# A change to a kernel

A Trainium2 kernel in raw Bass. Each change is traced through the code before it is run; then its result is given, and at the end why.

## The inputs

From the reference program:

~~~python
kernel_name = 'mk_decoder_preln_d1_seqx_r4_ae3bd0'
~~~

The reference program's inputs, by name, type and shape:

~~~text
x: float32 [8, 256, 256]
ctx_1024: float32 [8, 77, 256]
mask_BxSxS2_bk1: bool [8, 256, 77]
L0_attn_W_q: float32 [256, 256]
L0_attn_W_k: float32 [256, 256]
L0_attn_W_v: float32 [256, 256]
L0_attn_W_o: float32 [256, 256]
L0_xattn_W_Q: float32 [256, 1024]
L0_xattn_W_K: float32 [256, 1024]
L0_xattn_W_V: float32 [256, 1024]
L0_xattn_W_O: float32 [1024, 256]
L0_ffn_W_fc: float32 [1024, 256]
L0_ffn_b_fc: float32 [1024]
L0_ffn_A_fc: float32 [16, 256]
L0_ffn_B_fc: float32 [1024, 16]
L0_ffn_W_proj: float32 [256, 1024]
L0_ffn_b_proj: float32 [256]
L0_ffn_A_proj: float32 [16, 1024]
L0_ffn_B_proj: float32 [256, 16]
~~~

## The kernel

This version passes the check below. Parts that the changes do not touch are left out, as marked.

~~~python
from contextlib import ExitStack
import numpy as np
import concourse.bass as bass
from concourse import mybir
P = 128
F32 = mybir.dt.float32
F32R = mybir.dt.float32r
BF16 = mybir.dt.bfloat16
U8 = mybir.dt.uint8
ALU = mybir.AluOpType
ACT = mybir.ActivationFunctionType
AX_X = mybir.AxisListType.X
RMAX = bass.bass_isa.ReduceOp.max
EPS = 1e-5
QMAX = 127.0
ROUND = 12582912.0
NEG = -float(2.0 ** 100)
LORA_SCALE = 2.0
def decoder_layer(nc, x, ctxT, mask, wqT, wkT, wvT, woT, wQ, wK, wV, wO, wfcT, bfc, Afc, BfcT,
                  wpjT, bpj, Apj, BpjT, cos, sin, out):
    NB, T, D = x.shape
    QT = T // P
    KD = D // P
    H = 16
    DH = D // H
    HH = H // 2
    HI = DH // 2
    S2 = mask.shape[2]
    XD = wQ.shape[1]
    XM = XD // P
    DX = XD // H
    R = Afc.shape[0]
    F = wfcT.shape[1]
    FM = F // P
    PAIR = 2 * S2
    W = 256
    STK = 3 * DH
    SX = STK + 2
    SCALE = float(DH) ** -0.5
    XSCALE = float(DX) ** -0.5
    with ExitStack() as ctx:
        def sb(name, shape, dt=F32):
            return ctx.enter_context(nc.sbuf_tensor(name, shape, dt))
        def sem(name):
            return ctx.enter_context(nc.semaphore(name))
        bank = ctx.enter_context(nc.psum_tensor("banks", [P, 8, 512], F32))
# ... lines 47 to 52 left out
        sin_t = sb("sin_t", [P, T])
        bfc_t = sb("bfc_t", [P, FM])
# ... lines 55 to 66 stand in the diff
        st_a = sb("st_a", [P, QT, 6])
# ... lines 68 to 71 left out
        rot = sb("rot", [P, 2, 2, T])
# ... lines 73 to 80 left out
        probs = sb("probs", [P, 8, 3 * P])
# ... lines 82 to 87 left out
        x2 = sb("x2", [P, QT, D])
        st_b = sb("st_b", [P, QT, 6])
# ... lines 90 to 99 stand in the diff
        mask_bf = sb("mask_bf", [P, QT, 2, S2], BF16)
# ... lines 101 to 104 left out
        LOAD = KD * XD
        work = sb("work", [P, max(2 * LOAD, 4 * T + 16 * S2 + 3 * QT * D)])
# ... lines 107 to 112 left out
        x2b, xn_b, y = (work[:, o + j * QT * D:o + (j + 1) * QT * D].rearrange("p (q d) -> p q d", q=QT)
                        for j in range(3))
# ... lines 115 to 131 stand in the diff
        rot_dram = nc.dram_tensor("rot_dram", [2, 2, 2, P, T], F32, kind="Internal").ap()
# ... lines 133 to 144 stand in the diff
        xaT_ps, xaT_hi, xaT_lo = sem("xaT_ps"), sem("xaT_hi"), sem("xaT_lo")
        qk_ps, v_ps, v_ok = sem("qk_ps"), sem("v_ps"), sem("v_ok")
        trig, rot_ok, rot_hi, rot_lo = sem("trig"), sem("rot_ok"), sem("rot_hi"), sem("rot_lo")
        rot_st, stack_ld, shift_ld = sem("rot_st"), sem("stack_ld"), sem("shift_ld")
        s_ps, s_max = sem("s_ps"), sem("s_max")
        m_split, mT_ps, mT_ok = sem("m_split"), sem("mT_ps"), sem("mT_ok")
        st_ps, p_ok, pv_ps, causal_ok = sem("st_ps"), sem("p_ok"), sem("pv_ps"), sem("causal_ok")
        u_ok, ut_ps, rca_ok, att_ok = sem("u_ok"), sem("ut_ps"), sem("rca_ok"), sem("att_ok")
        atT_ps, att_hi, att_lo = sem("atT_ps"), sem("att_hi"), sem("att_lo")
        lna_ve, lnb_ve = sem("lna_ve"), sem("lnb_ve")
        o_ps, x1_ok = sem("o_ps"), sem("x1_ok")
        lnb_st, lnb_mv, lnb_rs, xn_b_ok = sem("lnb_st"), sem("lnb_mv"), sem("lnb_rs"), sem("xn_b_ok")
# ... lines 157 to 168 left out
        def elements(first, step):
            def run(eng):
# ... lines 171 to 176 left out
                step(NB - 1, NB - 2, None, None)
# ... lines 178 to 199 stand in the diff
            return w.rearrange("(k p) n -> p k n", p=P)
        @block.sync
        def _(sp):
# ... lines 203 to 213 stand in the diff
                sp.dma_start(x_in[:], x[n].rearrange("(q p) d -> p q d", p=P)).then_inc(x_ld, 16)
            def store_rotated(n):
                sp.wait_ge(stack_ld, 16 * STACK_DMAS * n)
                sp.sem_inc(waited_sp, 1)
                for w in range(2):
                    for piece, done in ((0, rot_hi), (1, rot_lo)):
                        sp.wait_ge(done, 2 * n + w + 1)
                        sp.sem_inc(waited_sp, 1)
                        sp.dma_start(rot_dram[w, piece].rearrange("j x t -> x j t"),
                                     rot_s[piece][:, w].bitcast(F32)).then_inc(rot_st, 16)
            def stacks(n, half):
# ... lines 225 to 227 left out
                if not (isinstance(n, int) and n == 0):
                    sp.wait_ge(st_ps, HH * (n - 1) + HH // 2 * (half + 1))
                    sp.sem_inc(waited_sp, 1)
                part = slice(half * HH // 2, (half + 1) * HH // 2)
                for w, (stack, pieces, one) in enumerate(((q_stack, 0, 2 * DH), (k_stack, DH, 0))):
                    rows = rot_dram[w].rearrange("c j (i g p) t -> p (c j i) g t", g=HH, p=2)
                    for p in range(2):
                        at = 64 * p + pieces
                        sp.dma_start(stack[at:at + 2 * DH, part, :].bitcast(F32),
                                     rows[p, :, part]).then_inc(stack_ld, 16)
                        at = 64 * p + one
                        sp.dma_start(stack[at:at + DH, part, :].bitcast(F32),
# ... lines 240 to 246 stand in the diff
                sp.dma_start(mask_u8[:], mask[b].rearrange("(q p) s -> p q s", p=P)).then_inc(mask_ld, 16)
                sp.wait_ge(s2_ps, 4 * b)
                sp.sem_inc(waited_sp, 1)
                for piece in range(2):
                    for p in range(2):
                        dst = k2[piece][64 * p:64 * p + DX, 0:XM * PAIR].bitcast(F32)
                        sp.dma_start(
                            dst.rearrange("p (m a s) -> p m a s", a=2, s=S2)[:, :, p, :],
                            k2_dram[piece, 64 * p:64 * p + DX].rearrange("p m (b s) -> p m b s", s=S2)[:, :, b, :]
# ... lines 256 to 272 stand in the diff
                    store_rotated(n)
# ... lines 274 to 291 left out
        def _(pool):
# ... lines 293 to 304 left out
            pool.memset(v_aug[:, :, :, DH:DH + 1], 1.0).then_inc(const_ok, 1)
# ... lines 306 to 345 stand in the diff
                    pool.wait_ge(ut_ps, a - 1)
                pool.tensor_tensor(rot[:, w, 0, :], tcos[:, 0, :], tsin[:, 1, :], ALU.subtract)
                pool.tensor_tensor(rot[:, w, 1, :], tcos[:, 1, :], tsin[:, 0, :], ALU.add).then_inc(rot_ok, 1)
                pool.wait_ge(rot_hi, 2 * a + w + 1)
                pool.wait_ge(rot_ok, 2 * a + w + 1)
                if w == 0 and not (isinstance(a, int) and a == 0):
                    pool.wait_ge(rot_st, 16 * 4 * a)
                pool.tensor_tensor(rot_s[1][:, w], rot[:, w], rot_s[0][:, w].bitcast(F32),
                                   ALU.subtract).then_inc(rot_lo, 1)
# ... lines 355 to 371 left out
            def residual_bias(b):
                pool.wait_ge(x2_ok, b + 1)
                pool.wait_ge(y_ok, b)
                for q in range(QT):
                    last = pool.tensor_tensor(x2b[:, q, :], x2[:, q, :], bpj_t[:], ALU.add)
# ... lines 377 to 390 stand in the diff
                    rotate(n, 0)
# ... lines 392 to 402 left out
                if A:
                    causal(a, 2)
# ... lines 405 to 417 stand in the diff
                    pool.wait_ge(y_ok, b + 1)
# ... lines 419 to 422 left out
        def _(pe):
# ... lines 424 to 427 left out
            def both(pr, *index):
# ... lines 429 to 435 stand in the diff
                        pe.wait_ge(kx_lo, n - 3)
                    for k in range(KD):
                        mm = product(bank[:, 3 + n % 4, 0:HS], both(wk2, slice(None), k, slice(m * P, m * P + P)),
                                     both(ctx_s, slice(None), k, slice(half * HS, (half + 1) * HS)),
                                     k == 0, k == KD - 1)
# ... lines 441 to 447 stand in the diff
                    n = 2 * t + half
                    if n >= 4:
                        pe.wait_ge(vx_ok, n - 3)
                    for k in range(KD):
                        mm = product(bank[0:rows, 3 + n % 4, :], both(ctx_s, slice(None), k, slice(t * P, t * P + rows)),
                                     both(wq2, slice(None), k, slice(half * 512, (half + 1) * 512)),
                                     k == 0, k == KD - 1)
# ... lines 455 to 473 stand in the diff
                    pe.wait_ge(trig, 2)
# ... lines 475 to 498 left out
            def scores(a, g, rotated):
# ... lines 500 to 513 left out
                for q in (1, 0):
                    for p in range(2):
                        rows = slice(64 * p, 64 * p + STK)
# ... lines 517 to 526 left out
            def shifted(a, g):
# ... lines 528 to 532 left out
                for k in (1, 0):
                    for p in range(2):
                        rows = slice(64 * p, 64 * p + SX)
# ... lines 536 to 538 left out
            def weigh(a, g):
# ... lines 540 to 544 left out
                dst = halves(2)[:, g % 2, :]
# ... lines 546 to 564 left out
                mm.then_inc(atT_ps, 1)
# ... lines 566 to 571 stand in the diff
                                     both(wo, slice(None), k), k == 0, k == KD - 1)
# ... lines 573 to 580 left out
            def queries(b, g):
                if g == 0:
# ... lines 583 to 588 stand in the diff
                        mm = product(halves(3 + g)[:, c, :], both(wq2, slice(None), k, slice(m * P, (m + 1) * P)),
                                     both(xbT, slice(None), k), k == 0, k == KD - 1)
                mm.then_inc(q2_ps, 1)
            def scores2(b, g):
# ... lines 593 to 598 left out
                for c in range(2):
                    m = 2 * g + c
                    dst = halves(3 + c)
# ... lines 602 to 630 left out
                mm.then_inc(c2_ps, 1)
# ... lines 632 to 637 stand in the diff
# ... lines 638 to 643 left out
            def hidden(b, g):
                if g == 0:
# ... lines 646 to 651 stand in the diff
                        mm = product(halves(3 + g)[:, c, :], both(wfc, slice(None), k, slice(m * P, (m + 1) * P)),
                                     both(xbT, slice(None), k), k == 0, k == KD - 1)
# ... lines 654 to 659 stand in the diff
# ... lines 660 to 664 left out
# ... lines 665 to 675 stand in the diff
                A, B, N, M = (e is not None for e in (a, b, n, m))
                if A:
                    rotated = n + 1 if N else a + 1
                if B:
# ... lines 680 to 686 left out
# ... lines 687 to 708 stand in the diff
# ... lines 709 to 741 left out
                if B:
# ... lines 743 to 748 stand in the diff
# ... lines 749 to 754 left out
                if A:
# ... lines 756 to 763 stand in the diff
# ... lines 764 to 783 left out
# ... lines 784 to 821 stand in the diff
# ... lines 822 to 829 left out
            def rotated(a, w):
                act.wait_ge(rot_ok, 2 * a + w + 1)
                if w == 0 and not (isinstance(a, int) and a == 0):
                    act.wait_ge(rot_st, 16 * 4 * a)
                copy(rot_s[0][:, w], rot[:, w], rot_hi)
# ... lines 835 to 838 left out
            def exponentials(a, g, rotated):
                act.wait_ge(st_ps, HH * a + g + 1)
                if g < 4:
                    if g == 0:
# ... lines 843 to 850 stand in the diff
                n = 2 * g % 8
                act.activation(probs[:, n:n + 2, :], bank[:, bk:bk + 2, P:4 * P], ACT.Exp,
                               scale=SCALE).then_inc(p_ok, 1)
            def unnormalised(a, c, rotated):
# ... lines 855 to 862 stand in the diff
                copy(attn_s[0].rearrange("p k t -> p (k t)"), bank[:, 0, :], att_hi)
# ... lines 864 to 900 left out
# ... lines 901 to 914 stand in the diff
                if A:
                    turned = n + 1 if N else a + 1
                if B:
# ... lines 918 to 934 left out
# ... lines 935 to 966 stand in the diff
# ... lines 967 to 987 left out
# ... lines 988 to 1024 stand in the diff
# ... lines 1025 to 1034 left out
                dve.tensor_scalar(rs[:], mv[:, :, 1:2], EPS, None, ALU.add).then_inc(ve_ok, 1)
            def norm(src, xn, mv, rs, sems, n):
# ... lines 1037 to 1056 left out
            def rotary(a, w):
                dve.wait_ge(qk_ps, 2 * a + w + 1)
                if w == 0:
                    if isinstance(a, int) and a == 0:
# ... lines 1061 to 1066 stand in the diff
                    dve.wait_ge(rot_ok, 2 * a + w)
                for dst, table in ((tcos, cos_t), (tsin, sin_t)):
                    last = dve.tensor_tensor(dst, halves(2 - w),
                                             table[:].rearrange("p t -> p () t").broadcast_to([P, 2, T]), ALU.mult)
                last.then_inc(trig, 1)
            def maxima(a, h):
# ... lines 1073 to 1076 left out
                dve.tensor_reduce(mneg[:, :, h % 2, h // 2], bank[:, h % 3, 0:3 * P].rearrange("p (c n) -> p c n", n=P),
                                  AX_X, ALU.max, negate=True).then_inc(s_max, 1)
# ... lines 1079 to 1099 left out
            def residual_a(a):
# ... lines 1101 to 1103 left out
                dve.tensor_tensor(x1[:], halves(0), x_res[:], ALU.add).then_inc(x1_ok, 1)
# ... lines 1105 to 1111 left out
            def statistics_b(b, n):
                dve.wait_ge(x1_ok if n == 0 else x2_ok, b + 1)
                statistics(x1 if n == 0 else x2, st_b, mv_b, rs_b, sems_b, lnb_ve, 2 * b + n)
            def norm_b(b, n):
                dve.wait_ge(xbT_ps, 2 * b + n)
                norm(x1 if n == 0 else x2, xn_b, mv_b, rs_b, sems_b, 2 * b + n)
            def xbT_part(b, n):
                dve.wait_ge(xbT_hi, 2 * b + n + 1)
                low(xbT[1][:].rearrange("p k t -> p (k t)"), bank[:, 7 * n, :],
# ... lines 1121 to 1124 left out
            def softmax2(b, g):
# ... lines 1126 to 1129 left out
                dve.tensor_reduce(mx2[:, r], ps, AX_X, ALU.max).then_inc(mx2_ok, 1)
# ... lines 1131 to 1146 left out
            def residual_b(b):
                dve.wait_ge(o2_ps, 4 * b + 4)
                dve.wait_ge(x2b_ok, b)
                dve.tensor_tensor(x2[:], halves(7), x1[:], ALU.add).then_inc(x2_ok, 1)
# ... lines 1151 to 1153 left out
            def result(b):
# ... lines 1155 to 1157 left out
                dve.tensor_tensor(y, halves(7), x2b, ALU.add).then_inc(y_ok, 1)
            def first():
                statistics_a(0)
# ... lines 1161 to 1173 stand in the diff
                A, B, N, M = (e is not None for e in (a, b, n, m))
                if B:
# ... lines 1176 to 1180 left out
                    mask_bias(b)
# ... lines 1182 to 1198 stand in the diff
                    softmax2(b, 1)
# ... lines 1200 to 1204 left out
                if A:
# ... lines 1206 to 1212 stand in the diff
# ... lines 1213 to 1245 left out
                if B:
                    residual_b(b)
                    statistics_b(b, 1)
# ... lines 1249 to 1264 stand in the diff
                if B:
# ... lines 1266 to 1270 left out
                if A:
# ... lines 1272 to 1279 stand in the diff
                    norm_b(a, 0)
# ... lines 1281 to 1289 left out
def rotary_tables(tokens, head_width, repeat):
    half = head_width // 2
    theta = np.float32(10000.0) ** (np.float32(-2.0) * np.arange(half, dtype=np.float32) / np.float32(head_width))
    angles = np.arange(tokens, dtype=np.float32)[None, :] * theta.astype(np.float32)[:, None]
    rows = [np.repeat(f(angles).astype(np.float32), repeat, axis=0) for f in (np.cos, np.sin)]
    return rows
def kernel(x, ctx_1024, mask_BxSxS2_bk1, L0_attn_W_q, L0_attn_W_k, L0_attn_W_v, L0_attn_W_o, L0_xattn_W_Q,
# ... lines 1297 to 1321 left out
    for name in IN_ORDER:
        a = np.ascontiguousarray(laid[name])
        arrays[f"in_{name}"] = a
        args.append(nc.dram_tensor(f"in_{name}", a.shape, mybir.dt.from_np(a.dtype), kind="ExternalInput").ap())
# ... lines 1326 to 1329 left out
~~~

## The check

Each version is built for the chip and then run in the instruction-level simulator with its race detector on. The run must end, and the outputs must be finite and agree with the reference within bounds. A version can fail by a data race, a semaphore race, a deadlock, NaN or inf, wrong values, a read of memory that it has not written, or a refusal by the build. The simulator fills memory that was never written with NaN and refuses most reads of bytes that still belong to an earlier tile.

## Change 1, to the kernel above

~~~diff
--- before.py
+++ after.py
@@ -55,12 +55,15 @@
         bpj_t = sb("bpj_t", [P, D])
         def pair(name, shape):
             return sb(name + "_hi", shape, F32R), sb(name + "_lo", shape, F32R)
-        wqkv = pair("wqkv", [P, KD, 3 * D])
-        wo = pair("wo", [P, KD, D])
-        wq2 = pair("wq2", [P, KD, XD])
-        wo2 = pair("wo2", [P, XM, D])
-        wfc = pair("wfc", [P, KD, F])
-        wpj = pair("wpj", [P, FM, D])
+        KW = (XM - 1) * PAIR + W
+        low_shapes = {"wqkv": [P, KD, 3 * D], "wo": [P, KD, D], "wq2": [P, KD, XD], "wo2": [P, XM, D],
+                      "wfc": [P, KD, F], "wpj": [P, FM, D], "q2": [P, XM, T], "k2": [P, KW]}
+        with ExitStack() as before:
+            raws = {name: before.enter_context(nc.sbuf_tensor(name + "_raw", [P, int(np.prod(shape[1:]))], F32))
+                    for name, shape in low_shapes.items()}
+        lows = {name: sb(name + "_lo", shape, F32R) for name, shape in low_shapes.items()}
+        wqkv, wo, wq2, wo2, wfc, wpj, q2, k2 = ((sb(name + "_hi", shape, F32R), lows[name])
+                                                for name, shape in low_shapes.items())
         x_in = sb("x_in", [P, QT, D])
         x_res = sb("x_res", [P, QT, D])
         xn_a = sb("xn_a", [P, QT, D])
@@ -90,10 +93,7 @@
         mv_b = sb("mv_b", [P, QT, 2])
         rs_b = sb("rs_b", [P, QT, 1])
         xbT = pair("xbT", [P, KD, T])
-        q2 = pair("q2", [P, XM, T])
         hid = q2
-        KW = (XM - 1) * PAIR + W
-        k2 = pair("k2", [P, KW])
         v2w = sb("v2", [P, XD])
         v2 = v2w[0:S2]
         mask_u8 = sb("mask_u8", [P, QT, S2], U8)
@@ -115,17 +115,21 @@
         NS = NB * S2
         HS = NS // 2
         VT = -(-NS // P)
-        raw = [work[:, 0:LOAD], work[:, LOAD:2 * LOAD]]
         wk2 = [v[:].rearrange("p m t -> p (m t)").rearrange("p (k n) -> p k n", k=KD) for v in q2]
         ctx_s = [v[:, 0:KD * NS].rearrange("p (k n) -> p k n", k=KD) for v in k2]
-        KG = KD * F // NS
-        k_stage = [[v[:].rearrange("p k n -> p (k n)")[:, 0:KG * NS].rearrange("p (m n) -> p m n", n=NS) for v in pr]
-                   for pr in (wfc, wpj, wo2)]
-        lora_b = probs[0:R].rearrange("p a b -> p (a b)")[:, 0:F]
-        v_stage = [v2w[:], rot[:].rearrange("p a b t -> p (a b t)")] + [
-            probs[:].rearrange("p a b -> p (a b)")[:, r * XD:(r + 1) * XD] for r in (1, 2)]
-        VR = len(v_stage)
-        wmax = sb("wmax", [P, 2])
+        k_slots = []
+        for m in range(3):
+            k_slots.append([work[:, (2 * m + c) * NS:(2 * m + c + 1) * NS].bitcast(F32R) for c in range(2)])
+        for m in range(3):
+            k_slots.append([v[:].rearrange("p k n -> p (k n)")[:, m * NS:(m + 1) * NS] for v in wo2])
+        for m in range(2):
+            k_slots.append([probs[:].rearrange("p a b -> p (a b)")[:, (2 * m + c) * NS:(2 * m + c + 1) * NS].bitcast(F32R)
+                            for c in range(2)])
+        K_GROUP = [0, 0, 0, 1, 1, 1, 2, 2]
+        K_STORES = [16 * 2 * K_GROUP.count(g) for g in range(3)]
+        v_stage = [work[:, t * XD:(t + 1) * XD] for t in range(4)] + [v2w[:]]
+        lora_b, lora_a = (raws["q2"][0:R, r * F:(r + 1) * F] for r in range(2))
+        wmax = sb("wmax", [P, 2, 2])
         wscale = sb("wscale", [P, 2])
         winv = sb("winv", [P, 2])
         k2_dram = nc.dram_tensor("k2_dram", [2, P, XM, NS], F32, kind="Internal").ap()
@@ -133,12 +137,15 @@
         v2_dram = nc.dram_tensor("v2_dram", [NS, XD], F32, kind="Internal").ap()
         block = ctx.enter_context(nc.Block())
         const_ld, const_ok, k2_zero = sem("const_ld"), sem("const_ok"), sem("k2_zero")
-        raw_ld = [sem(f"raw{r}_ld") for r in range(2)] + [sem(f"raw{r}_reld") for r in range(2)]
-        w_hi, w_lo = sem("w_hi"), sem("w_lo")
-        kx_ps, kx_hi, kx_lo, kx_st = sem("kx_ps"), sem("kx_hi"), sem("kx_lo"), sem("kx_st")
-        vx_ps, vx_ok, vx_st = sem("vx_ps"), sem("vx_ok"), [sem(f"vx_st{r}") for r in range(VR)]
-        lora_up_ld, lora_down_ld, lora_ps = sem("lora_up_ld"), sem("lora_down_ld"), sem("lora_ps")
-        wmax_ok, wmax_all, wstep = sem("wmax_ok"), sem("wmax_all"), sem("wstep")
+        weights = ("qkv", "ctx", "wk", "wv", "wo", "fc", "pj", "wo2", "wq")
+        w_ld = [sem(f"{w}_ld") for w in weights]
+        w_hi = [sem(f"{w}_hi") for w in weights]
+        w_lo = [sem(f"{w}_lo") for w in weights]
+        kx_ps, kx_hi, kx_lo, kx_st = sem("kx_ps"), sem("kx_hi"), sem("kx_lo"), [sem(f"kx_st{g}") for g in range(3)]
+        vx_ps, vx_ok, vx_st = sem("vx_ps"), sem("vx_ok"), sem("vx_st")
+        lora_ld, lora_rows_ld, up_ps, down_ps, lora_add = sem("lora_ld"), sem("lora_rows_ld"), sem("up_ps"), sem("down_ps"), sem("lora_add")
+        wmax_ok, wmax_all = sem("wmax_ok"), sem("wmax_all")
+        wstep = [sem("fc_step"), sem("pj_step")]
         waited_sp, waited_dve, waited_pool = sem("waited_sp"), sem("waited_dve"), sem("waited_pool")
         x_ld, xres_ld = sem("x_ld"), sem("xres_ld")
         lna_st, lna_mv, lna_rs, xn_a_ok = sem("lna_st"), sem("lna_mv"), sem("lna_rs"), sem("xn_a_ok")
@@ -178,22 +185,17 @@
                 step(None, NB - 1, None, None)
             return run
         STACK_DMAS = 16
-        QKV_W, WK_W, CTX_W, WV_W, WO_W, WO2_W, FC_W, WQ_W, PJ_W = range(9)
-        K_GROUPS = [(g, min(KG, XM - g)) for g in range(0, XM, KG)]
+        QKV_W, CTX_W, WK_W, WV_W, WO_W, FC_W, PJ_W, WO2_W, WQ_W = range(9)
         split_to = [[v[:].rearrange("p k n -> p (k n)") for v in wqkv],
-                    [v.rearrange("p k n -> p (k n)") for v in wk2],
-                    [v[:, 0:KD * NS] for v in k2]] + [
-                    [v[:].rearrange("p k n -> p (k n)") for v in pr] for pr in (wq2, wo, wo2, wfc, wq2, wpj)]
-        raw_of = [raw[k % 2][:, 0:split_to[k][0].shape[1]] for k in range(9)]
-        V_STORES = [16 * len(range(r, VT, VR)) for r in range(VR)]
+                    [v[:, 0:KD * NS] for v in k2],
+                    [v.rearrange("p k n -> p (k n)") for v in wk2]] + [
+                    [v[:].rearrange("p k n -> p (k n)") for v in pr] for pr in (wq2, wo, wfc, wpj, wo2, wq2)]
+        raw_of = [raws[name][:, 0:pieces[1].shape[1]] for name, pieces in
+                  zip(("wqkv", "k2", "q2", "wq2", "wo", "wfc", "wpj", "wo2", "wq2"), split_to)]
         RAW_DMAS = [3, 1, 1, 1, 1, 1, 1, 1, 1]
-        raw_sem = [raw_ld[k] if k < 2 else raw_ld[2 + k % 2] for k in range(9)]
-        raw_count = [16 * RAW_DMAS[k] if k < 2 else 16 * (k // 2) for k in range(9)]
         def load_raw(eng, k, *views):
-            if k >= 2:
-                eng.wait_ge(w_lo, k - 1)
             for dst, src in views:
-                eng.dma_start(dst, src).then_inc(raw_sem[k], 16)
+                eng.dma_start(dst, src).then_inc(w_ld[k], 16)
         def tiles(k, n):
             return raw_of[k].rearrange("p (k n) -> p k n", n=n)
         def rows(w):
@@ -203,11 +205,27 @@
             sp.dma_start(x_in[:], x[0].rearrange("(q p) d -> p q d", p=P)).then_inc(x_ld, 16)
             load_raw(sp, QKV_W, *[(tiles(QKV_W, 3 * D)[:, :, j * D:(j + 1) * D], rows(w))
                               for j, w in enumerate((wqT, wkT, wvT))])
-            load_raw(sp, WK_W, (tiles(WK_W, XD), rows(wK)))
             sp.dma_start(cos_t[:], cos).then_inc(const_ld, 16)
             sp.dma_start(sin_t[:], sin).then_inc(const_ld, 16)
+            load_raw(sp, CTX_W, (tiles(CTX_W, NS), rows(ctxT)))
+            load_raw(sp, WK_W, (tiles(WK_W, XD), rows(wK)))
+            load_raw(sp, WV_W, (tiles(WV_W, XD), rows(wV)))
+            load_raw(sp, WO_W, (tiles(WO_W, D), rows(woT)))
+            load_raw(sp, FC_W, (tiles(FC_W, F), rows(wfcT)))
+            load_raw(sp, PJ_W, (tiles(PJ_W, D), rows(wpjT)))
             sp.dma_start(bfc_t[:], bfc).then_inc(const_ld, 16)
             sp.dma_start(bpj_t[:], bpj.broadcast_to([P, D])).then_inc(const_ld, 16)
+            sp.dma_start(x2[0:R, 0, :], Afc).then_inc(lora_ld, 16)
+            sp.dma_start(x2[0:R, 1, :], BpjT).then_inc(lora_ld, 16)
+            def store_keys(m):
+                sp.wait_ge(kx_lo, 2 * m + 2)
+                for piece in range(2):
+                    sp.dma_start(k2_dram[piece, :, m, :], k_slots[m][piece].bitcast(F32)).then_inc(kx_st[K_GROUP[m]], 16)
+            def later_weights():
+                sp.wait_ge(kx_st[1], K_STORES[1])
+                load_raw(sp, WO2_W, (tiles(WO2_W, D), rows(wO)))
+                sp.wait_ge(vx_ps, 2 * VT)
+                load_raw(sp, WQ_W, (tiles(WQ_W, XD), rows(wQ)))
             def load_x(n):
                 sp.wait_ge(xn_a_ok, n)
                 sp.sem_inc(waited_sp, 1)
@@ -240,7 +258,8 @@
                                      rows[p, 0:DH, part]).then_inc(stack_ld, 16)
             def context(b):
                 if isinstance(b, int) and b == 0:
-                    sp.wait_ge(kx_st, 16 * 2 * len(K_GROUPS))
+                    for g in range(3):
+                        sp.wait_ge(kx_st[g], K_STORES[g])
                     sp.wait_ge(k2_zero, 1)
                 sp.wait_ge(mask_ok, b)
                 sp.sem_inc(waited_sp, 1)
@@ -256,17 +275,20 @@
                         ).then_inc(k2_ld, 16)
             def context_values(b):
                 if isinstance(b, int) and b == 0:
-                    for r in range(VR):
-                        sp.wait_ge(vx_st[r], V_STORES[r])
-                    sp.wait_ge(lora_ps, 2)
+                    sp.wait_ge(vx_st, 16 * VT)
                 sp.wait_ge(c2_ps, 4 * b)
                 sp.sem_inc(waited_sp, 1)
                 sp.dma_start(v2, v2_dram.rearrange("(b s) n -> b s n", s=S2)[b]).then_inc(v2_ld, 16)
             def first():
                 load_x(1)
                 store_rotated(0)
+                for m in range(3):
+                    store_keys(m)
                 stacks(0, 0)
                 stacks(0, 1)
+                for m in range(3, XM):
+                    store_keys(m)
+                later_weights()
                 store_rotated(1)
             def step(a, b, n, m):
                 if n is not None and b is not None:
@@ -306,40 +328,24 @@
             pool.memset(k_stack[:].bitcast(F32), 1.0).then_inc(const_ok, 1)
             def quantiser(n):
                 pool.wait_ge(wmax_ok, n + 1)
-                pool.partition_all_reduce(wmax[:, 1:2], wmax[:, 0:1], P, RMAX).then_inc(wmax_all, 1)
-                pool.wait_ge(wstep, 6 * n + 1)
-            def start_b():
-                def store_keys(c):
-                    m, count = K_GROUPS[c]
-                    pool.wait_ge(kx_lo, 2 * (m + count))
-                    for piece in range(2):
-                        pool.dma_start(k2_dram[piece, :, m:m + count, :],
-                                       k_stage[c][piece][:, 0:count].bitcast(F32)).then_inc(kx_st, 16)
-                def store_values(t):
-                    rows_t = min(P, NS - t * P)
-                    pool.wait_ge(vx_ok, 2 * t + 2)
-                    pool.dma_start(v2_dram[t * P:t * P + rows_t, :], v_stage[t % VR][0:rows_t]).then_inc(vx_st[t % VR], 16)
-                load_raw(pool, WO_W, (tiles(WO_W, D), rows(woT)))
-                pool.dma_start(x2[0:R, 0, :], Afc).then_inc(lora_up_ld, 16)
-                pool.dma_start(lora_b, BfcT).then_inc(lora_up_ld, 16)
-                load_raw(pool, WO2_W, (tiles(WO2_W, D), rows(wO)))
-                load_raw(pool, FC_W, (tiles(FC_W, F), rows(wfcT)))
-                store_keys(0)
-                store_values(0)
-                quantiser(0)
-                store_values(1)
-                for c in range(1, len(K_GROUPS)):
-                    store_keys(c)
-                for t in range(2, VT):
-                    store_values(t)
+                pool.partition_all_reduce(wmax[:, n, 1:2], wmax[:, n, 0:1], P, RMAX).then_inc(wmax_all, 1)
+            def lora_rows():
+                pool.wait_ge(kx_ps, 2 * XM)
+                pool.dma_start(lora_b, BfcT).then_inc(lora_rows_ld, 16)
+                pool.dma_start(lora_a, Apj).then_inc(lora_rows_ld, 16)
+            def store_values(t):
+                rows_t = min(P, NS - t * P)
+                pool.wait_ge(vx_ok, 2 * t + 2)
+                pool.dma_start(v2_dram[t * P:t * P + rows_t, :], v_stage[t][0:rows_t]).then_inc(vx_st, 16)
+            def clear_keys():
+                pool.wait_ge(vx_ps, 2 * VT)
                 for v in k2:
                     last = pool.memset(v[:].bitcast(F32), 0.0)
                 last.then_inc(k2_zero, 1)
-                pool.dma_start(x2[0:R, 1, :], BpjT).then_inc(lora_down_ld, 16)
-                pool.wait_ge(vx_st[0], V_STORES[0])
-                pool.dma_start(v2[0:R, :], Apj).then_inc(lora_down_ld, 16)
-                load_raw(pool, WQ_W, (tiles(WQ_W, XD), rows(wQ)))
-                load_raw(pool, PJ_W, (tiles(PJ_W, D), rows(wpjT)))
+            def split_lo(k):
+                pool.wait_ge(w_hi[k], 1)
+                pool.tensor_tensor(split_to[k][1], raw_of[k], split_to[k][0].bitcast(F32),
+                                   ALU.subtract).then_inc(w_lo[k], 1)
             def rotate(a, w):
                 pool.wait_ge(trig, 2 * a + w + 1)
                 if w == 0 and not (isinstance(a, int) and a < 2):
@@ -377,14 +383,17 @@
                 last.then_inc(x2b_ok, 1)
             def first():
                 inverse_deviation(rs_a, lna_ve, lna_rs, 0)
-                load_raw(pool, CTX_W, (tiles(CTX_W, NS), rows(ctxT)))
-                load_raw(pool, WV_W, (tiles(WV_W, XD), rows(wV)))
                 rotate(0, 0)
                 rotate(0, 1)
                 inverse_deviation(rs_a, lna_ve, lna_rs, 1)
+                quantiser(0)
+                lora_rows()
+                quantiser(1)
                 rotate(1, 0)
                 rotate(1, 1)
-                start_b()
+                for t in range(VT):
+                    store_values(t)
+                clear_keys()
             def step(a, b, n, m):
                 A, B, N, M = (e is not None for e in (a, b, n, m))
                 if B and N:
@@ -405,13 +414,15 @@
                     causal(a, 3)
                 if M:
                     inverse_deviation(rs_a, lna_ve, lna_rs, m)
+                if A and not B:
+                    split_lo(FC_W)
                 if A:
                     for g in range(4, HH):
                         causal(a, g)
                 if B:
                     residual_bias(b)
                 if A and not B:
-                    quantiser(1)
+                    split_lo(PJ_W)
                 if A:
                     inverse_deviation(rs_b, lnb_ve, lnb_rs, 2 * a)
                 if B:
@@ -429,7 +440,8 @@
                 return [v[index] for v in pr]
             def keys(m):
                 if m == 0:
-                    pe.wait_ge(w_lo, CTX_W + 1)
+                    pe.wait_ge(w_lo[CTX_W], 1)
+                    pe.wait_ge(w_lo[WK_W], 1)
                 for half in range(2):
                     n = 2 * m + half
                     if n >= 4:
@@ -441,7 +453,7 @@
                     mm.then_inc(kx_ps, 1)
             def values2(t):
                 if t == 0:
-                    pe.wait_ge(w_lo, WV_W + 1)
+                    pe.wait_ge(w_lo[WV_W], 1)
                     pe.wait_ge(kx_lo, 2 * XM)
                 rows = min(P, NS - t * P)
                 for half in range(2):
@@ -455,19 +467,20 @@
                     mm.then_inc(vx_ps, 1)
             def lora_up():
                 pe.wait_ge(vx_ok, 2 * VT)
-                pe.wait_ge(lora_up_ld, 16 * 2)
-                for k in range(KD):
-                    for half in range(2):
-                        mm = pe.matmul(bank[:, 3 + 2 * k + half, :], x2[0:R, 0, k * P:(k + 1) * P],
-                                       lora_b[:, half * 512:(half + 1) * 512], start=True, stop=True)
-                mm.then_inc(lora_ps, 1)
+                pe.wait_ge(lora_ld, 16 * 2)
+                pe.wait_ge(lora_rows_ld, 16 * 2)
+                for c in range(4):
+                    k, half = divmod(c, 2)
+                    pe.matmul(bank[:, 3 + c, :], x2[0:R, 0, k * P:(k + 1) * P], lora_b[:, half * 512:(half + 1) * 512],
+                              start=True, stop=True).then_inc(up_ps, 1)
             def lora_down():
-                pe.wait_ge(lora_down_ld, 16 * 2)
-                pe.wait_ge(wstep, 6)
-                for m in range(FM):
-                    mm = pe.matmul(bank[:, 3 + m // 2, (m % 2) * D:(m % 2 + 1) * D], v2[0:R, m * P:(m + 1) * P],
-                                   x2[0:R, 1, :], start=True, stop=True)
-                mm.then_inc(lora_ps, 1)
+                for c in range(4):
+                    pe.wait_ge(lora_add, c + 1)
+                    for j in range(2):
+                        m = 2 * c + j
+                        mm = pe.matmul(bank[:, 3 + c, j * D:(j + 1) * D], lora_a[:, m * P:(m + 1) * P], x2[0:R, 1, :],
+                                       start=True, stop=True)
+                    mm.then_inc(down_ps, 1)
             def transpose_a(a):
                 pe.wait_ge(xn_a_ok, a + 1)
                 if isinstance(a, int) and a == 1:
@@ -566,6 +579,8 @@
             def output_a(a):
                 pe.wait_ge(att_hi, a + 1)
                 pe.wait_ge(att_lo, a + 1)
+                if isinstance(a, int) and a == 0:
+                    pe.wait_ge(w_lo[WO_W], 1)
                 for q in range(QT):
                     for k in range(KD):
                         mm = product(halves(0)[:, q, :], both(attn_s, slice(None), k, slice(q * P, (q + 1) * P)),
@@ -583,6 +598,8 @@
                     pe.wait_ge(xbT_hi, 2 * b + 1)
                     pe.wait_ge(xbT_lo, 2 * b + 1)
                     pe.wait_ge(gl_ok, 4 * b)
+                    if isinstance(b, int) and b == 0:
+                        pe.wait_ge(w_lo[WQ_W], 1)
                 for c in range(2):
                     m = 2 * g + c
                     for k in range(KD):
@@ -632,6 +649,8 @@
             def output2(b, g):
                 if g == 0:
                     pe.wait_ge(y_ok, b)
+                    if isinstance(b, int) and b == 0:
+                        pe.wait_ge(w_lo[WO2_W], 1)
                 pe.wait_ge(c2_hi, 4 * b + g + 1)
                 pe.wait_ge(c2_lo, 4 * b + g + 1)
                 for c in range(2):
@@ -646,6 +665,8 @@
                     pe.wait_ge(xbT_hi, 2 * b + 2)
                     pe.wait_ge(xbT_lo, 2 * b + 2)
                     pe.wait_ge(c2_lo, 4 * b + 4)
+                    if isinstance(b, int) and b == 0:
+                        pe.wait_ge(w_lo[FC_W], 1)
                 for c in range(2):
                     m = 2 * g + c
                     for k in range(KD):
@@ -654,6 +675,8 @@
                 mm.then_inc(fc_ps, 1)
             def project_down(b, g):
                 pe.wait_ge(hid_lo, 4 * b + g + 1)
+                if g == 0 and isinstance(b, int) and b == 0:
+                    pe.wait_ge(w_lo[PJ_W], 1)
                 for c in range(2):
                     m = 2 * g + c
                     for q in range(QT):
@@ -665,11 +688,15 @@
             def first():
                 pe.wait_ge(const_ok, 7)
                 transpose_a(0)
-                pe.wait_ge(w_lo, QKV_W + 1)
+                pe.wait_ge(w_lo[QKV_W], 1)
                 project(0, 0)
                 project(0, 1)
                 project_v(0)
+                for pr in range(4):
+                    keys(pr)
                 transpose_a(1)
+                for pr in range(4, XM):
+                    keys(pr)
                 project(1, 0)
                 project(1, 1)
             def step(a, b, n, m):
@@ -687,22 +714,18 @@
                     scores2(b, 0)
                     queries(b, 3)
                 if A and not B:
-                    for pr in range(XM):
-                        keys(pr)
+                    values2(0)
+                    values2(1)
                 if A:
                     scores(a, 0, rotated)
                 if B:
                     scores2(b, 1)
                 if A:
                     scores(a, 1, rotated)
-                if A and not B:
-                    values2(0)
                 if B:
                     transpose2(b, 0)
                 if A:
                     scores(a, 2, rotated)
-                if A and not B:
-                    values2(1)
                 if B:
                     weigh2(b, 0)
                     scores2(b, 2)
@@ -743,6 +766,7 @@
                     weigh2(b, 3)
                 if A and not B:
                     lora_up()
+                    lora_down()
                 if B:
                     output2(b, 3)
                 if A:
@@ -756,8 +780,6 @@
                     shifted(a, 4)
                     shifted(a, 5)
                     weigh(a, 1)
-                    if not B:
-                        lora_down()
                     shifted(a, 6)
                 if B:
                     hidden(b, 0)
@@ -784,38 +806,31 @@
                 if B:
                     for g in range(4):
                         project_down(b, g)
-                if A and not B:
-                    pe.wait_ge(w_lo, PJ_W + 1)
             elements(first, step)(pe)
         @block.scalar
         def _(act):
             def split_hi(k):
-                act.wait_ge(raw_sem[k], raw_count[k])
-                if k == WQ_W:
-                    act.wait_ge(vx_ps, 2 * VT)
-                if k == WO2_W:
-                    act.wait_ge(kx_st, 16 * 2 * len(K_GROUPS))
                 if k == FC_W:
-                    act.wait_ge(wstep, 6)
-                if k == PJ_W:
-                    act.wait_ge(wstep, 12)
-                act.activation(split_to[k][0], raw_of[k], ACT.Copy).then_inc(w_hi, 1)
+                    act.wait_ge(lora_add, 4)
+                elif k == PJ_W:
+                    act.wait_ge(lora_add, 8)
+                else:
+                    act.wait_ge(w_ld[k], 16 * RAW_DMAS[k])
+                act.activation(split_to[k][0], raw_of[k], ACT.Copy).then_inc(w_hi[k], 1)
             def keys(m):
                 for half in range(2):
                     n = 2 * m + half
                     act.wait_ge(kx_ps, n + 1)
-                    act.activation(k_stage[m // KG][0][:, m % KG, half * HS:(half + 1) * HS], bank[:, 3 + n % 4, 0:HS],
+                    act.activation(k_slots[m][0][:, half * HS:(half + 1) * HS], bank[:, 3 + n % 4, 0:HS],
                                    ACT.Copy).then_inc(kx_hi, 1)
             def values2(t):
                 rows = min(P, NS - t * P)
-                if t == 1:
-                    act.wait_ge(rot_lo, 4)
-                if t >= VR:
-                    act.wait_ge(vx_st[t % VR], 16 * (t // VR))
+                if t == 0:
+                    act.wait_ge(kx_st[0], K_STORES[0])
                 for half in range(2):
                     n = 2 * t + half
                     act.wait_ge(vx_ps, n + 1)
-                    act.activation(v_stage[t % VR][0:rows, half * 512:(half + 1) * 512], bank[0:rows, 3 + n % 4, :],
+                    act.activation(v_stage[t][0:rows, half * 512:(half + 1) * 512], bank[0:rows, 3 + n % 4, :],
                                    ACT.Copy).then_inc(vx_ok, 1)
             def copy(dst, src, done):
                 act.activation(dst, src, ACT.Copy).then_inc(done, 1)
@@ -843,8 +858,7 @@
                         act.wait_ge(pv_ps, 4 * a)
                         act.wait_ge(rot_ok, 2 * rotated)
                         if isinstance(a, int) and a == 0:
-                            for r in range(2, VR):
-                                act.wait_ge(vx_st[r], V_STORES[r])
+                            act.wait_ge(kx_st[2], K_STORES[2])
                 else:
                     act.wait_ge(pv_ps, 4 * a + g // 2 - 1)
                 bk = shifted_banks(a, g)[1]
@@ -855,8 +869,6 @@
                 act.wait_ge(pv_ps, 4 * a + 2 * c + 2)
                 if c == 0:
                     act.wait_ge(rot_lo, 2 * rotated)
-                    if isinstance(a, int) and a == 0:
-                        act.wait_ge(vx_st[1], V_STORES[1])
                 copy(unnorm[:, 2 * c:2 * c + 2], halves(2), u_ok)
             def attention_hi(a):
                 act.wait_ge(atT_ps, a + 1)
@@ -901,14 +913,20 @@
             def first():
                 xaT_part(0)
                 split_hi(QKV_W)
+                split_hi(CTX_W)
                 split_hi(WK_W)
                 rotated(0, 0)
                 rotated(0, 1)
                 values(0)
+                keys(0)
+                keys(1)
+                split_hi(WV_W)
+                keys(2)
+                keys(3)
                 xaT_part(1)
-                split_hi(CTX_W)
-                rotated(1, 0)
-                rotated(1, 1)
+                for pr in range(4, XM):
+                    keys(pr)
+                split_hi(WO_W)
                 act.wait_ge(const_ld, 16 * 4)
             def step(a, b, n, m):
                 A, B, N, M = (e is not None for e in (a, b, n, m))
@@ -935,32 +953,29 @@
                     exponentials2(b, 3)
                     context_hi(b, 2)
                 if A and not B:
-                    for pr in range(XM // 2):
-                        keys(pr)
-                    split_hi(WV_W)
-                    split_hi(WO_W)
-                    for pr in range(XM // 2, XM):
-                        keys(pr)
-                    for t in range(VT):
+                    values2(0)
+                    rotated(1, 0)
+                    values2(1)
+                    rotated(1, 1)
+                    for t in range(2, VT):
                         values2(t)
+                    split_hi(WO2_W)
                 if B:
                     probabilities2(b, 3)
                 if A:
                     maxima(a)
                 if B:
                     context_hi(b, 3)
-                if A and not B:
-                    split_hi(WO2_W)
                 if A:
                     for g in range(2):
                         exponentials(a, g, turned)
                 if A and not B:
-                    split_hi(FC_W)
+                    split_hi(WQ_W)
                 if A:
                     for g in range(2, 4):
                         exponentials(a, g, turned)
                 if A and not B:
-                    split_hi(WQ_W)
+                    split_hi(FC_W)
                 if B:
                     xbT_part(b, 1)
                 if A:
@@ -988,37 +1003,41 @@
         @block.vector
         def _(dve):
             def split_lo(k):
-                dve.wait_ge(w_hi, k + 1)
+                dve.wait_ge(w_hi[k], 1)
                 dve.tensor_tensor(split_to[k][1], raw_of[k], split_to[k][0].bitcast(F32),
-                                  ALU.subtract).then_inc(w_lo, 1)
+                                  ALU.subtract).then_inc(w_lo[k], 1)
             def largest(n, k):
-                dve.wait_ge(raw_sem[k], raw_count[k])
-                dve.tensor_reduce(wmax[:, 0:1], raw_of[k], AX_X, ALU.max,
+                dve.wait_ge(w_ld[k], 16)
+                dve.tensor_reduce(wmax[:, n, 0:1], raw_of[k], AX_X, ALU.max,
                                   apply_absolute_value=True).then_inc(wmax_ok, 1)
             def scale(n, k):
                 dve.wait_ge(wmax_all, n + 1)
-                dve.tensor_scalar(wscale[:, n:n + 1], wmax[:, 1:2], 1.0 / QMAX, None, ALU.mult).then_inc(wstep, 1)
-                dve.wait_ge(wstep, 6 * n + 1)
-                dve.reciprocal(winv[:, n:n + 1], wscale[:, n:n + 1]).then_inc(wstep, 1)
+                dve.tensor_scalar(wscale[:, n:n + 1], wmax[:, n, 1:2], 1.0 / QMAX, None, ALU.mult).then_inc(wstep[n], 1)
+                dve.wait_ge(wstep[n], 1)
+                dve.reciprocal(winv[:, n:n + 1], wscale[:, n:n + 1]).then_inc(wstep[n], 1)
             def quantise(n, k, part):
                 w = raw_of[k]
-                dve.wait_ge(wstep, 6 * n + 2 + part)
+                dve.wait_ge(wstep[n], 2 + part)
                 if part == 0:
-                    dve.tensor_scalar(w, w, winv[:, n:n + 1], ROUND, ALU.mult, ALU.add).then_inc(wstep, 1)
+                    dve.tensor_scalar(w, w, winv[:, n:n + 1], ROUND, ALU.mult, ALU.add).then_inc(wstep[n], 1)
                 elif part == 1:
-                    dve.tensor_scalar(w, w, ROUND, QMAX, ALU.subtract, ALU.min).then_inc(wstep, 1)
+                    dve.tensor_scalar(w, w, ROUND, QMAX, ALU.subtract, ALU.min).then_inc(wstep[n], 1)
                 else:
-                    dve.tensor_scalar(w, w, -QMAX - 1.0, wscale[:, n:n + 1], ALU.max, ALU.mult).then_inc(wstep, 1)
+                    dve.tensor_scalar(w, w, -QMAX - 1.0, wscale[:, n:n + 1], ALU.max, ALU.mult).then_inc(wstep[n], 1)
             def add_lora(n, k):
-                w = raw_of[k]
-                dve.wait_ge(wstep, 6 * n + 5)
-                dve.wait_ge(lora_ps, n + 1)
-                dve.scalar_tensor_tensor(out=w, in0=bank[:, 3:7, :].rearrange("p b n -> p (b n)"), scalar=LORA_SCALE,
-                                         in1=w, op0=ALU.mult, op1=ALU.add).then_inc(wstep, 1)
+                for c in range(4):
+                    w = raw_of[k][:, c * 512:(c + 1) * 512]
+                    if c == 0:
+                        dve.wait_ge(wstep[n], 5)
+                    dve.wait_ge((up_ps, down_ps)[n], c + 1)
+                    dve.scalar_tensor_tensor(out=w, in0=bank[:, 3 + c, :], scalar=LORA_SCALE, in1=w,
+                                             op0=ALU.mult, op1=ALU.add).then_inc(lora_add, 1)
             def keys(m):
                 for half in range(2):
                     n = 2 * m + half
-                    hi, lo = (v[:, m % KG, half * HS:(half + 1) * HS] for v in k_stage[m // KG])
+                    hi, lo = (v[:, half * HS:(half + 1) * HS] for v in k_slots[m])
+                    if m == 6 and half == 0:
+                        dve.wait_ge(rot_ok, 2)
                     dve.wait_ge(kx_hi, n + 1)
                     dve.tensor_tensor(lo, bank[:, 3 + n % 4, 0:HS], hi.bitcast(F32), ALU.subtract).then_inc(kx_lo, 1)
             def statistics(src, st, mv, rs, sems, ve_ok, n):
@@ -1061,6 +1080,8 @@
                         dve.wait_ge(const_ld, 16 * 4)
                     else:
                         dve.wait_ge(rot_ok, 2 * a)
+                        if isinstance(a, int) and a == 1:
+                            dve.wait_ge(kx_st[2], K_STORES[2])
                     if not (isinstance(a, int) and a < 2):
                         dve.wait_ge(pv_ps, 4 * (a - 1))
                 else:
@@ -1161,13 +1182,25 @@
                 norm_a(0)
                 xaT_part(0)
                 split_lo(QKV_W)
+                rotary(0, 0)
+                split_lo(CTX_W)
+                rotary(0, 1)
                 split_lo(WK_W)
-                rotary(0, 0)
-                rotary(0, 1)
                 statistics_a(1)
+                keys(0)
+                keys(1)
                 norm_a(1)
+                keys(2)
+                split_lo(WV_W)
+                keys(3)
                 xaT_part(1)
-                split_lo(CTX_W)
+                keys(4)
+                keys(5)
+                largest(0, FC_W)
+                keys(6)
+                keys(7)
+                split_lo(WO_W)
+                largest(1, PJ_W)
                 rotary(1, 0)
                 rotary(1, 1)
             def step(a, b, n, m):
@@ -1182,17 +1215,10 @@
                     for g in range(3):
                         queries(b, g)
                     softmax2(b, 0)
-                if A and not B:
-                    for pr in range(XM // 2):
-                        keys(pr)
-                    split_lo(WV_W)
-                    split_lo(WO_W)
-                    for pr in range(XM // 2, XM):
-                        keys(pr)
                 if A:
                     maxima(a, 0)
                 if A and not B:
-                    largest(0, FC_W)
+                    scale(0, FC_W)
                 if B:
                     sums2(b, 0)
                     queries(b, 3)
@@ -1206,7 +1232,7 @@
                     maxima(a, 4)
                     maxima(a, 5)
                 if A and not B:
-                    scale(0, FC_W)
+                    scale(1, PJ_W)
                 if B:
                     context_lo(b, 0)
                     softmax2(b, 2)
@@ -1249,16 +1275,13 @@
                     norm_b(b, 1)
                     xbT_part(b, 1)
                 if A and not B:
+                    split_lo(WO2_W)
                     add_lora(0, FC_W)
-                    split_lo(WO2_W)
-                    split_lo(FC_W)
                 if M:
                     statistics_a(m)
                     norm_a(m)
                 if A and not B:
                     split_lo(WQ_W)
-                    largest(1, PJ_W)
-                    scale(1, PJ_W)
                     for part in range(3):
                         quantise(1, PJ_W, part)
                     add_lora(1, PJ_W)
@@ -1272,8 +1295,6 @@
                     attention_lo(a)
                 if B:
                     hidden_lo(b, 2)
-                if A and not B:
-                    split_lo(PJ_W)
                 if A:
                     residual_a(a)
                     statistics_b(a, 0)
~~~

### Trace

1. Hunks in diff order.
- Tensors: `raws` are opened and closed, then `lows` take the same sizes in the same order. `q2` and `k2` move there.
- Staging: `k_slots` in `work`, `wo2` and `probs`. `v_stage` is four slices of `work` plus `v2w`. `lora_b` and `lora_a` sit in `raws["q2"]`. `wmax` becomes [P,2,2].
- Semaphores: `w_ld`, `w_hi`, `w_lo` per weight; `kx_st` is a list, `vx_st` a scalar; new `up_ps`, `down_ps`, `lora_add`, and `wstep` per matrix.
- SP: nearly all loads first, then `store_keys` and `later_weights`.
- Pool: `lora_rows`, `store_values`, `clear_keys`, `split_lo` for FC and PJ.
- PE: keys move into `first`, values 0 and 1 to the start of step 0, `lora_down` directly after `lora_up`.
- ACT and DVE: splits, keys, values, maxima and quantising are reordered.

2. Do the raw slices match their pieces? Printed loops fix two halves of 512 for XD and F=1024, with D=256 from `halves` use and KD=2. XM=FM=8. Raw names in order: wqkv, k2, q2, wq2, wo, wfc, wpj, wo2, wq2. `split_to` has wqkv, k2, wk2 (q2), wq2, wo, wfc, wpj, wo2, wq2. They agree. With raws and lows at one address, `tensor_tensor(split_to[k][1], raw_of[k], ...)` is an elementwise in-place subtract at equal indices, which is harmless. The address reuse follows from release and equal sizes, although the allocator itself is not printed. Peak space hardly changes: `wmax` grows by 8 bytes per partition.

3. Do the key slots fit and survive? `K_GROUP` has eight entries, so stores are 96, 96 and 64. Slots 0 to 2 use work[0:6*NS], slots 3 to 5 use both `wo2` pieces, and slots 6 and 7 use probs[0:4*NS]. Reuse of `work` by ACT waits `kx_st[0]`. The `wo2` raw load waits `kx_st[1]` at 96. ACT exponentials into `probs` wait `kx_st[2]` at 64, and `rotary(1, 0)` waits the same. Slot 6 against the a=0 rotary temporaries: DVE waits `rot_ok` 2 and ACT has waited it in `rotated(0,1)`. Those reuses close.

4. Can the key pipeline lock? PE keys(0..3) end with n=7, needing `kx_lo` 4. DVE keys(0), keys(1) supply four before `norm_a(1)`. Then `transpose_a(1)` needs `xn_a_ok` 2, which follows. keys(4) starts at n=8 with `kx_lo` 5, and n=15 needs 12, supplied by DVE keys up to 5. DVE keys(6) waits `rot_ok` 2, already reachable. `rotary(1, 0)` waits for SP stores 6 and 7, which SP issues after stacks(0,*) without needing PE scores. No cycle.

5. Can `later_weights` lock? SP waits `vx_ps` 10 for VT=5 (five is the most that `v_stage` holds). ACT values2(0) needs `kx_st[0]`. `rotated(1,0)` needs `rot_ok` 3 and `rot_st` 64, from `store_rotated(0)`, issued earlier. Pool reaches rotate(1,0) after `quantiser(1)`, whose maximum DVE takes before rotary(1,0). Values 2 to 4 on PE are in lines left out, but nothing printed in front of them waits on `store_rotated(1)`. No cycle seen.

6. LoRA data. `lora_rows` waits `kx_ps` 16, so every read of wk2 is over before q2 bytes are overwritten. Up: c=0..3 gives k,half=(0,0),(0,1),(1,0),(1,1), matching column c*512 of FC. Down: m=2c+j lands at bank 3+c, column j*256, matching PJ. The second start=True in a bank clears bits, not data, so the first product stays. `lora_down` waits `lora_add` c+1 before overwriting bank 3+c. Counts 4 and 8 fit ACT's waits. `wstep[n]` goes 1,2,3,4,5, and `add_lora` waits 5.

7. Does the earlier `lora_down` lock? PE now stops until DVE `add_lora(0)`. DVE needs `split_lo(WO2_W)`, whose ACT half precedes the exponentials. Lines 1213 to 1245 on DVE are left out, so any need there for later PE work stays unseen. ACT `split_hi(WQ_W)` needs only its load, and exponentials 2, 3 precede `split_hi(FC_W)`. Pool `split_lo(FC_W)` follows causal 3, which those exponentials feed. The printed part is acyclic.

8. Who protects the value stages? ACT writes v_stage[0..3] = work[0:4096]. Pool issues `pool.dma_start(v2_dram[...], v_stage[t][0:rows_t]).then_inc(vx_st, 16)`. The DMA reads `work` until its increment arrives. The only reader of `vx_st` is SP: `sp.wait_ge(vx_st, 16 * VT)` in `context_values(0)`. An unchanged hidden line could not hold another, as the name was a list of semaphores before.

9. Who writes `work` next? `x2b, xn_b, y` are slices `work[:, o + j*QT*D : ...]`. `xn_b` lies within the first 4096 words whatever `o` is, since 4*T+16*S2+3*QT*D=1024+16*S2+1536 stays below 4096 for S2 up to 96. For NS at most 640 with the usual batch this holds; slices 2 and 3 cover the place suggested by the size formula. In step 0 DVE runs `norm_b(a, 0)` with a=0, writing `xn_b`. Is that ordered after the stores? Its waits are `xbT_ps` 0 and the statistics semaphores.

10. Follow the possible chains. Pool's `inverse_deviation(rs_b, ...)` comes after issuing the stores, but issue is not completion. `clear_keys` waits `vx_ps`, which is PE's count. PE `lora_up` waits `vx_ok`, which covers ACT's writes, not the DMA reads. `split_lo(WQ_W)` depends on a load behind `vx_ps`. None carries `vx_st`. The Trainium skill's DMA page says the completion semaphore is the ordering an author has, so the write-after-read has no edge. Before the change, `work` held raws whose last reader was DVE itself, `split_lo(PJ_W)`, in front of the statistics whose semaphores DVE waits for before `norm_b`; that protection is gone.

11. An escape remains: SP might issue the `x_res` load behind `context_values(0)`, giving DVE a path through `xres_ld`. Those SP lines are left out. `context_values(b)` waits `c2_ps` 4*b, a late event, so an `x_res` load behind it would be an unnatural order.

12. Other places: `clear_keys` waits all readers of ctx_s. The `wq2` reload waits `vx_ps` 10. Banks 3 to 6 are handed from `add_lora(1)` to queries(0) through `xbT_lo`, later on DVE. `v2w` is refilled after `vx_st`. These hold.

13. Forecast: the fault most likely met is DVE's `xn_b` write in step 0 over `work` bytes that Pool's value-store DMAs may still read. Passing would need an unseen SP order such as that of step 11. A deadlock through unseen DVE lines ranks far below.

Verdict before the run: it fails with a data race (chance of passing: 36 in 100).

### Result

The version failed with a data race.

~~~text
RaceCondition: Single-core race (core 0)
WRITE(work) without proper synchronization with prior op READ(work) that updates vx_st to 48, but this WRITE only waited on vx_st >= 0. The prior op is SDMA packets on SWDGE queue 0 (qPoolDynamic) engines 0,1,2,3,4,5,6,7,8,9,10,11,12,13,14,15 (#4 on engine 0).
Prior Instruction I-502 :  PL DMACopy wait:S[vx_ok]>=6 out=[dt.float32@v2_dram_set+262144:[[1024, 128], [1, 1024]]] in=[dt.float32@work_set+2048:[[4096, 128], [1, 1024]]] queue=qPoolDynamic mode=Copy oob_is_err=True cce_op=AluOpType.bypass single_packet=False ant_dge_precooked=False  update:S[vx_st]+=16
Current Instruction I-4987 : DVE TensorScalarPtr wait:S[lnb_rs]>=1 out=[dt.float32@work_set+2768:[[4096, 128], [1, 256]]] in=[dt.float32@x1_set:[[512, 128], [1, 256]], dt.float32@mv_b_set:[[4, 128], [1, 1]], dt.float32@rs_b_set:[[2, 128], [1, 1]]] op0=AluOpType.subtract reverse0=False op1=AluOpType.mult reverse1=False apply_transpose=False is_tensor_scalar_addr=False is_scalar_tensor_tensor=False is_tensor_tensor_scan=False negate_second_output=False 
~~~

## Trying a fix

Steps 8 to 10 found this. The prior read is Pool's `store_values(2)` (I-502, offset 2048, `vx_st` 48); the write is DVE's `norm_b(0, 0)` (I-4987, offset 2768, 256 columns). DVE must wait for `vx_st` 16 * VT; the other uses of `work` follow it.

~~~diff
--- before.py
+++ after.py
@@ -1135,4 +1135,6 @@
                 statistics(x1 if n == 0 else x2, st_b, mv_b, rs_b, sems_b, lnb_ve, 2 * b + n)
             def norm_b(b, n):
+                if n == 0 and isinstance(b, int) and b == 0:
+                    dve.wait_ge(vx_st, 16 * VT)
                 dve.wait_ge(xbT_ps, 2 * b + n)
                 norm(x1 if n == 0 else x2, xn_b, mv_b, rs_b, sems_b, 2 * b + n)
~~~

The wait counts all VT stores, so every read of `work` by the shared semaphore's DMAs has ended before `xn_b` is written. Later `x2b`, `y` and cross-attention writes likely follow through DVE. It should not lock: `add_lora(0)` already needs `lora_up`, which waits for all of `vx_ok`, and Pool's stores need nothing later. The remaining risk is a fault in step 1 or in left-out lines that this race hid. Chance of passing: 83 in 100.

The patched version passed the check.

The run confirms that the wait in `norm_b` removes the race and that the build does not deadlock; it was not run on a chip. The patch cures the fault. It gives up any overlap of the first `xn_b` write with the stores, including those whose slices it does not touch. "the other uses of `work` follow it" rests on left-out lines; the check only bears it out in the simulator.

## Why change 1 failed

The rule comes from the Trainium skill's DMA page: only the full completion count shows that a DMA is done. All `VT` stores share `vx_st`, so the count to wait for is `16 * VT`, which is 80 with the five stores that step 5 takes.

Before the change the value stages lay in `v2w`, `rot` and `probs`. The bytes of `xn_b` were in `raw[1]`, whose last reader was DVE's own `split_lo(WQ_W)`.

On a chip a late store could send normalised activations to `v2_dram`; nothing bounds it, though the stores are issued much earlier.

The trace in hindsight. The trace's forecast was right, by the real cause. Steps 8 to 10 decided it.

Step 9 is false in "stays below 4096 for S2 up to 96": at 96 the sum 1024+1536+1536 is exactly 4096. Step 10's `split_lo(PJ_W)` did come last among the raws in `work`; the bytes of `xn_b` belonged to index 7, which is odd and used `raw[1]`, while PJ used `work[:, 0:2048]`.

The base of `xn_b` rested on left-out lines until the message gave it. The message also closes step 11: no SP order reached DVE. Step 11 is false in calling the `c2_ps` wait "a late event" there: for b=0, the call it considers, `sp.wait_ge(c2_ps, 4 * b)` waits for 0 and holds nothing. The patched version, with one wait added, settles the deadlock doubts of steps 5 and 7 for the simulator.

To carry over. When a change moves DMA source staging into a buffer that is later used for scratch, list every later writer of those bytes and find for each a path from the store's full completion count. A wait in another queue that passes nothing on to the writer, or the stores having been issued, is no such path.
